# A change to a kernel

A Trainium2 kernel in raw Bass. Each change is traced through the code before it is run; then its result is given, and at the end why.

## The inputs

From the reference program:

~~~python
kernel_name = 'mk_cond_seq_d2_seqx_r4_0ddc69'
~~~

The reference program's inputs, by name, type and shape:

~~~text
x: float32 [4, 512, 256]
cond_1024: float32 [4, 256]
L0_cond_ln1_w: float32 [256]
L0_cond_ln1_b: float32 [256]
L0_cond_ln2_w: float32 [256]
L0_cond_ln2_b: float32 [256]
L0_cond_wq: float32 [256, 256]
L0_cond_bq: float32 [256]
L0_cond_wk: float32 [256, 256]
L0_cond_bk: float32 [256]
L0_cond_wv: float32 [256, 256]
L0_cond_bv: float32 [256]
L0_cond_wo: float32 [256, 256]
L0_cond_bo: float32 [256]
L0_cond_wt_attn: float32 [256, 512]
L0_cond_bt_attn: float32 [512]
L0_cond_wt_ffn: float32 [256, 512]
L0_cond_bt_ffn: float32 [512]
L0_cond_w1: float32 [256, 1024]
L0_cond_b1: float32 [1024]
L0_cond_w2: float32 [1024, 256]
L0_cond_b2: float32 [256]
L1_cond_Wm: float32 [256, 1536]
L1_cond_bm: float32 [1536]
L1_cond_Lam_re: float32 [64]
L1_cond_Lam_im: float32 [64]
L1_cond_B_re: float32 [64, 256]
L1_cond_B_im: float32 [64, 256]
L1_cond_C_re: float32 [256, 64]
L1_cond_C_im: float32 [256, 64]
L1_cond_D_diag: float32 [256]
L1_cond_log_step: float32 [64]
L1_cond_Wc: float32 [256, 512]
L1_cond_bc: float32 [512]
L1_cond_W1: float32 [256, 1024]
L1_cond_b1: float32 [1024]
L1_cond_W2: float32 [1024, 256]
L1_cond_b2: float32 [256]
~~~

## The kernel

This version passes the check below. Parts that the changes do not touch are left out, as marked.

~~~python
import math
from contextlib import ExitStack
import concourse.bass as bass
from concourse import mybir
F32 = mybir.dt.float32
F32R = mybir.dt.float32r
I32 = mybir.dt.int32
ALU = mybir.AluOpType
ACT = mybir.ActivationFunctionType
AX_X = mybir.AxisListType.X
P = 128
B, S, D = 4, 512, 256
H, HD = 16, 16
F = 1024
NS = 64
KT = D // P
TT = S // P
FT = F // P
# ... lines 19 to 23 left out
LAG = 6
NMOD = 24
M_SHIFT0, M_SCALE0, M_SHIFT1, M_SCALE1 = 0, 2, 4, 6
M_SHIFT2, M_SCALE2, M_GATE_A, M_SHIFTF, M_SCALEF, M_GATE_F = 8, 10, 12, 14, 16, 18
M_SCALEC, M_SHIFTC = 20, 22
VEC_SIZES = [("ln1_w", 2), ("ln1_b", 2), ("ln2_w", 2), ("ln2_b", 2), ("bq", 2), ("bk", 2), ("bmod", NMOD),
             ("b1_0", FT), ("b1_1", FT), ("d_diag", 2), ("lam_re", 1), ("lam_im", 1), ("log_step", 1)]
VEC = {}
# ... lines 32 to 38 stand in the diff
    if first:
        steps[0] += [("V", 0, 0)]
        steps[1] += [("V", 0, 1), ("Q", 0, 1)]
        steps[2] += [("K", 0, 1)]
# ... lines 43 to 90 left out
def positive(b):
    return not (isinstance(b, int) and b <= 0)
def cond_seq_kernel(nc, x, vecs, cond, wmod, bgate, wqkv, bv, wo, bo, w1_0, w2_0, b2_0,
                    b_st, b_sw, c_st, c_sw, w1_1, w2_1, b2_1, out):
    ctx = ExitStack()
    with ctx:
        def sb(name, shape, dt=F32):
            return ctx.enter_context(nc.sbuf_tensor(name, shape, dt))
        def sem(name):
            return ctx.enter_context(nc.semaphore(name))
        X = sb("X", [P, B * TT, D])
        STK = sb("STK", [P, 2 * H * S], F32R)
        PT = sb("PT", [P, TT * 4 * S])
        SRCQ = sb("SRCQ", [P, 2, 2, S], F32R)
        SRCK = sb("SRCK", [P, 2, 3, S], F32R)
# ... lines 106 to 109 left out
        XN = sb("XN", [P, 2, KT, S], F32R)
        XH = sb("XH", [P, TT, D])
        AO = sb("AO", [P, 6144])
        WO = sb("WO", [P, KT, D])
        VEC_SB = sb("VEC_SB", [P, NVEC])
        COND = sb("COND", [P, KT, B])
# ... lines 116 to 118 left out
        GATE_A = sb("GATE_A", [P, B, D])
        GATE_F = sb("GATE_F", [P, B, D])
        MT = sb("MT", [P, NMOD, B])
        ONE_S = sb("ONE_S", [P, KT, B])
        AB = sb("AB", [P, 4, 2, KT, B])
        DG = sb("DG", [P, KT, B])
        STAT = sb("STAT", [P, TT, 6])
        MV = sb("MV", [P, TT, 2])
        VE = sb("VE", [P, TT])
        RSTD = sb("RSTD", [P, TT])
        MINUS_HALF = sb("MINUS_HALF", [P, TT])
        MX = sb("MX", [P, 2, 4, TT])
# ... lines 131 to 137 stand in the diff
        WMOD = PT[:, 0:2 * NMOD * P].rearrange("p (k n) -> p k n", k=KT)
        WQV = WQ[:, :].rearrange("p (s k n) -> p s k n", s=2, k=KT)
        VS = AO[:, 0:1024].rearrange("p (t n) -> p t n", t=TT)
        VA = AO[:, 1024:3072].rearrange("p (o t h d) -> p o t h d", o=2, t=TT, h=8)
# ... lines 142 to 145 left out
        BG = AO[:, 3072:3584].rearrange("p (g n) -> p g n", g=2)
        ROWS = AO[:, 3584:4096]
        W1P = STK[:, 0:4096].rearrange("p (s k n) -> p s k n", s=2, k=KT)
# ... lines 149 to 158 left out
        TAB_C, TAB_S = AO[:, 0:512], AO[:, 512:1024]
# ... lines 160 to 169 left out
        PS = [ctx.enter_context(nc.psum_tensor(f"bank{i}", [P, 512], F32)) for i in range(4, 8)]
        PS1 = ctx.enter_context(nc.psum_tensor("banks0_3", [P, 4, 512], F32))
        bank = [PS1[:, i, :] for i in range(4)] + [p[:, :] for p in PS]
        PV, MISC = bank[6], bank[7]
        T_BANK, UP_BANK, DOWN_BANK, S5_BANK = 0, 2, 4, 6
# ... lines 175 to 188 left out
        s_x = [sem(f"x_loaded{b}") for b in range(B)]
        s_small = sem("small_loaded")
        s_wq = sem("wqkv_loaded")
        s_wmod_a = sem("wmod_attn_loaded")
        s_wmod_b = sem("wmod_rest_loaded")
        s_rows = sem("rows_loaded")
        s_const_rows = sem("constant_rows_placed")
        s_w1raw = sem("w1_raw_loaded")
        s_w2raw = sem("w2_raw_loaded")
        s_raw1 = sem("block1_raw_loaded")
        s_s5raw = sem("s5_raw_loaded")
        s_out = sem("out_stored")
        ident_ready = sem("ident_ready")
# ... lines 202 to 208 stand in the diff
        xn_hi, xn_ready = sem("xn_hi"), sem("xn_ready")
        misc_full, misc_free = sem("misc_full"), sem("misc_free")
        src_hi, src_dup = sem("src_hi"), sem("src_dup")
        mx_hi = sem("mx_hi")
        stack_ready = [sem(f"stack_ready{h}") for h in range(H)]
        negmax_ready = [sem(f"negmax_ready{q}") for q in range(QUADS)]
        s1_full, s1_free = sem("s1_full"), sem("s1_free")
        s2_full, exp_done = sem("s2_full"), sem("exp_done")
        pv_done, pv_evac = sem("pv_done"), sem("pv_evac")
        va_ready = sem("va_ready")
        rc_ready = sem("rc_ready")
        x_bias = sem("x_bias")
        ffn = {n: sem(f"{n}_ffn") for n in
               ("t_full", "xnf", "up_full", "h_hi", "h_lo", "down_ft", "down_full", "down_free",
                "w1_hi", "w1_lo", "w2_hi", "w2_lo", "gated")}
        gb2_ready = sem("gb2_ready")
        waits_carried = sem("waits_carried")
        s5_tables, s5_inputs = sem("s5_tables"), sem("s5_inputs")
# ... lines 227 to 232 stand in the diff
        FRAMES = LAYERS * B
        W_CHUNKS = 2
        WN = FT // W_CHUNKS
        def ffn_batch(f, layer):
# ... lines 237 to 265 left out
        def ln_xhat_dve(dve, n, b):
            dve.wait_ge(ln_rstd, n + 1)
            for tt in range(TT):
                op = nc.vector.tensor_scalar(XH[:, tt, :], x_tile(b, tt), MV[:, tt, 0:1], RSTD[:, tt:tt + 1],
                                             ALU.subtract, ALU.mult)
            op.then_inc(ln_xhat, 1)
# ... lines 272 to 290 left out
        def _(sp):
# ... lines 292 to 313 left out
            def stack(b, h):
                o, r = h // 8, HD * (h % 8)
                alone(sp, src_dup, b * 2 + (o + 1))
                if positive(b):
                    alone(sp, exp_done, b * 64 + (16 * (h // 4 + 1) - 64))
                nc.sync.dma_start(QS[0:32, h, :].bitcast(F32), SRCQ[r:r + HD, o, :, :].bitcast(F32))\
                    .then_inc(stack_ready[h], 16)
                nc.sync.dma_start(QS[32:64, h, :].bitcast(F32), SRCQ[r:r + HD, o, :, :].bitcast(F32))\
                    .then_inc(stack_ready[h], 16)
                nc.sync.dma_start(KS[0:32, h, :].bitcast(F32), SRCK[r:r + HD, o, 0:2, :].bitcast(F32))\
                    .then_inc(stack_ready[h], 16)
                nc.sync.dma_start(KS[32:64, h, :].bitcast(F32), SRCK[r:r + HD, o, 1:3, :].bitcast(F32))\
                    .then_inc(stack_ready[h], 16)
            def negmax(q, turn):
                alone(sp, misc_free, turn + 1)
                for part, row in ((0, MAX_HI), (1, MAX_LO)):
                    nc.sync.dma_start(QS[row:row + 1, 4 * q:4 * q + 4, :].bitcast(F32),
                                      NEGMX[:, q, part, :].bitcast(F32)).then_inc(negmax_ready[q], 16)
            def frame(b, kind):
                turns = numbered(b, kind)
                for s in range(16):
                    for t, what, _, i in turns[s]:
                        if what == "MX":
                            negmax(i, t)
                    if kind != "tail" and s < 10:
# ... lines 339 to 346 stand in the diff
            frame(B - 1, "last")
            frame(B, "tail")
            sp.wait_ge(ffn["w1_lo"], W_CHUNKS)
            sp.dma_start(WRAW[:, :], w2_0).then_inc(s_w2raw, 16)
            sp.wait_ge(pv_done, 16 * B)
            sp.dma_start(B2_0, b2_0.partition_broadcast(P)).then_inc(s_s5raw, 16)
            sp.dma_start(B2_1, b2_1.partition_broadcast(P)).then_inc(s_s5raw, 16)
            for dst, src in ((B_ST, b_st), (B_SW, b_sw), (C_ST, c_st), (C_SW, c_sw)):
                sp.dma_start(dst, src).then_inc(s_s5raw, 16)
            sp.dma_start(RAW1, w1_1).then_inc(s_raw1, 16)
            sp.dma_start(RAW2, w2_1).then_inc(s_raw1, 16)
            ov = out.rearrange("b (t p) d -> p (b t) d", p=P)
            for b in range(B):
                sp.wait_ge(ffn["down_free"], 2 * (B + b + 1))
                sp.dma_start(ov[:, b * TT:(b + 1) * TT, :], X[:, b * TT:(b + 1) * TT, :]).then_inc(s_out, 16)
            sp.wait_ge(s_out, 16 * B)
        @block.gpsimd
        def _(pool):
# ... lines 365 to 376 left out
            def link(op):
                chain[0] += 1
                op.then_inc(pool_chain, 1)
                pool.wait_ge(pool_chain, chain[0])
            def over_b(name):
                return vecs_of(name).unsqueeze(2).to_broadcast([P, KT, B])
            def mt(t):
                return MT[:, t:t + KT, :]
# ... lines 385 to 387 left out
            def affine(ln, scale, shift, w, bias):
                link(g.tensor_scalar(ONE_S[:, :, :], mt(scale), 1.0, None, ALU.add))
                link(g.tensor_tensor(AB[:, ln, 0, :, :], ONE_S[:, :, :], over_b(w), ALU.mult))
                link(g.tensor_tensor(AB[:, ln, 1, :, :], ONE_S[:, :, :], over_b(bias), ALU.mult))
                return g.tensor_tensor(AB[:, ln, 1, :, :], AB[:, ln, 1, :, :], mt(shift), ALU.add)
            affine(0, M_SCALE0, M_SHIFT0, "ln1_w", "ln1_b").then_inc(ab_ready, 1)
            g.memset(VA[:, :, :, :, HD:2 * HD].rearrange("p o t h d -> p (o t h) d"), 1.0).then_inc(const_ready, 1)
            def dup_turn(t, o):
                alone(pool, misc_free, t + 1)
                g.tensor_copy(SRCK[:, o, 2, :], SRCK[:, o, 0, :].bitcast(F32)).then_inc(src_dup, 1)
# ... lines 398 to 403 left out
            def col(name):
                cols.setdefault(name, len(cols))
                assert len(cols) <= MAG_COL
                return SC[:, cols[name]:cols[name] + 1]
            def ts(dst, src, s1, op0, s2=None, op1=ALU.bypass):
                link(g.tensor_scalar(dst, src, s1, s2, op0, op1) if s2 is not None
                     else g.tensor_scalar(dst, src, s1, None, op0))
            def tt_(dst, a, b_, op):
                link(g.tensor_tensor(dst, a, b_, op))
# ... lines 413 to 432 left out
            def lambda_bar():
                lre, lim = vec("lam_re", 0), vec("lam_im", 0)
                dt, mag, th = col("dt"), col("mag"), col("th")
# ... lines 436 to 439 left out
                n, r, t, r2, si, co = col("n"), col("r"), col("t"), col("r2"), col("si"), col("co")
# ... lines 441 to 465 left out
                sin, cos = col("sin"), col("cos")
                tt_(sin, si, even, ALU.mult)
                tt_(t, co, odd, ALU.mult)
                tt_(sin, sin, t, ALU.add)
                tt_(sin, sin, sg_s, ALU.mult)
                tt_(cos, co, even, ALU.mult)
# ... lines 472 to 478 stand in the diff
                tt_(lb_re, mag, cos, ALU.mult)
                ts(lb_re, lb_re, 1.0, ALU.subtract)
                tt_(lb_im, mag, sin, ALU.mult)
# ... lines 482 to 494 left out
                sgn, nci, scr, s2 = col("sgn"), col("nci"), col("scr"), col("s2")
                link(g.memset(sgn[0:NS, :], 1.0))
                link(g.memset(sgn[NS:P, :], -1.0))
                tt_(nci, sgn, ci, ALU.mult)
# ... lines 499 to 526 stand in the diff
                ts(BB[:, 0, :], B_ST, cr, ALU.mult)
                ts(PART[:, :], B_SW, nci, ALU.mult)
                tt_(BB[:, 0, :], BB[:, 0, :], PART[:, :], ALU.add)
                ts(BB[:, 1, :], B_ST, ci, ALU.mult)
                ts(PART[:, :], B_SW, scr, ALU.mult)
# ... lines 532 to 537 stand in the diff
                    if kind in ("first", "middle") and s == 0:
                        ln_rstd_pool(pool, LN_ATT + 1 + b)
                    for t, what, bb, i in turns[s]:
                        if what == "K":
# ... lines 542 to 546 left out
                            va_fill(1)
                    if kind != "first" and kind != "tail" and s == 1:
                        alone(pool, pv_done, b * 16 - 8)
                        va_fill(0)
# ... lines 551 to 558 stand in the diff
                        if s == 3:
# ... lines 560 to 577 stand in the diff
            frame(B - 1, "last")
            ln_rstd_pool(pool, LN_FFN)
            def gated_weights(j):
                for i in range(2):
# ... lines 582 to 616 left out
        def _(act):
# ... lines 618 to 627 left out
            def turn(t, what, b, i):
                if what == "LT":
                    act.wait_ge(misc_full, t + 1)
                    if positive(b):
                        act.wait_ge(xn_ready, 2 * b + (i - 1))
                    a.activation(XNF[:, i, :], MISC, ACT.Identity, bias=ab(0, 1, i, b), scale=ab(0, 0, i, b))\
                        .then_inc(misc_free, 1)
                if what in ("Q", "K"):
                    act.wait_ge(misc_full, t + 1)
                    if positive(b) and what == "Q":
                        act.wait_ge(s1_full, 32 * b + (16 * i + 10 - 32))
                        for h in range(8 * i + 5, 8 * i + 8):
                            act.wait_ge(stack_ready[h], 64 * b)
                    src, bias = (SRCQ, "bq") if what == "Q" else (SRCK, "bk")
                    a.activation(src[:, i, 0, :], MISC, ACT.Identity, bias=vec(bias, i)).then_inc(src_hi, 1)
                if what == "MX":
                    act.wait_ge(misc_full, t + 1)
                    if positive(b):
                        act.wait_ge(negmax_ready[i], 32 * b)
                    a.activation(NEGMX[:, i, 0, :], MISC[0:16, 0:P], ACT.Copy, scale=-1.0).then_inc(mx_hi, 1)
                if what == "OB":
                    act.wait_ge(misc_full, t + 1)
                    a.activation(OF[:, i, :], MISC, ACT.Copy).then_inc(misc_free, 1)
            act.wait_ge(ab_ready, 1)
# ... lines 652 to 660 stand in the diff
                for j in js:
                    act.wait_ge(s2_full, 4 * g + (j + 1))
                    if j == 0 and not (isinstance(g, int) and g < 4):
                        act.wait_ge(pv_done, g - 3)
                    a.activation(PTV[:, kt, j, :], bank[4 + j % 2], ACT.Exp, scale=SCALE).then_inc(exp_done, 1)
            def xnf_out(f, layer):
                ln, b = (1, 3)[layer], ffn_batch(f, layer)
                for k in range(KT):
                    act.wait_ge(ffn["t_full"], 2 * f + (k + 1))
                    act.wait_ge(xn_ready, 2 * f + (2 * B + k - 1))
                    a.activation(XNF[:, k, :], bank[T_BANK + k], ACT.Identity, bias=ab(ln, 1, k, b),
                                 scale=ab(ln, 0, k, b)).then_inc(ffn["xnf"], 1)
            def frame(b, kind):
                turns = numbered(b, kind)
                for s in range(16 if kind != "tail" else LAG + 1):
# ... lines 676 to 678 left out
                    for one in turns[s][0:1]:
                        turn(*one)
                    if has_p2:
# ... lines 682 to 693 stand in the diff
                frame(b, "middle")
            frame(B - 1, "last")
            frame(B, "tail")
            TAIL = numbered(B, "tail")
# ... lines 698 to 700 left out
            def ffn_frame(f, layer, with_s5, with_next, next_s5):
# ... lines 702 to 704 left out
                for ft in range(FT):
                    act.wait_ge(n["up_full"], FT * f + (ft + 1))
                    if positive(f) or ft >= 2:
                        act.wait_ge(n["h_lo"], FT * f + (ft - 1))
# ... lines 709 to 746 left out
                if isinstance(f, int) and f == 0:
# ... lines 748 to 751 left out
                    a.activation(WB[:, 0, :, :], BBT[:, :, :], ACT.Copy).then_inc(s5["wb_hi"], 1)
            ffn_frames(act, ffn_frame)
        @block.vector
        def _(dve):
# ... lines 756 to 769 stand in the diff
            mt_out(0)
            def turn(t, what, b, i):
                if what == "LT":
                    dve.wait_ge(misc_free, t + 1)
                    xn_split_dve(dve, b, i, XNF, xn_part, xn_hi, xn_ready)
                    return
                dve.wait_ge(misc_full, t + 1)
                if what in ("Q", "K"):
                    src, bias, second = (SRCQ, "bq", 0) if what == "Q" else (SRCK, "bk", 1)
                    dve.wait_ge(src_hi, 4 * b + (2 * i + second + 1))
                    v.scalar_tensor_tensor(src[:, i, 1, :], MISC, vec(bias, i), src[:, i, 0, :].bitcast(F32),
                                           ALU.add, ALU.subtract).then_inc(misc_free, 1)
                if what == "V":
                    if positive(b):
                        dve.wait_ge(va_ready, 2 * b)
                    v.tensor_tensor(VS[:, 2 * i:2 * i + 2, :], MISC.rearrange("p (a n) -> p a n", a=2),
                                    BV[:, :].unsqueeze(1).to_broadcast([P, 2, D]), ALU.add).then_inc(misc_free, 1)
                if what == "MX":
                    dve.wait_ge(mx_hi, QUADS * b + (i + 1))
                    v.scalar_tensor_tensor(NEGMX[:, i, 1, :], MISC[0:16, 0:P], -1.0,
                                           NEGMX[:, i, 0, :].bitcast(F32), ALU.mult, ALU.subtract)\
                        .then_inc(misc_free, 1)
                if what == "OT":
                    o = MISC.rearrange("p (t j c) -> p t j c", t=TT, j=4)
                    v.reciprocal(RC[:, :].rearrange("p (t j) -> p t j", t=TT), o[:, :, :, HD]).then_inc(rc_ready, 1)
                    dve.wait_ge(rc_ready, QUADS * b + (i + 1))
                    v.tensor_tensor(OTK[:, :, 64 * i:64 * i + 64].rearrange("p t (j d) -> p t j d", j=4),
                                    o[:, :, :, 0:HD],
                                    RC[:, :].rearrange("p (t j) -> p t j", t=TT).unsqueeze(3)
                                    .to_broadcast([P, TT, 4, HD]), ALU.mult).then_inc(misc_free, 1)
                if what == "WO":
                    dve.wait_ge(x_bias, b + 1)
                    v.tensor_tensor(x_pair(b, i), x_pair(b, i), MISC.rearrange("p (a n) -> p a n", a=2), ALU.add)\
                        .then_inc(misc_free, 1)
            turn(0, "LT", 0, 0)
            turn(1, "LT", 0, 1)
            turn(2, "Q", 0, 0)
            turn(3, "K", 0, 0)
# ... lines 808 to 819 stand in the diff
                v.reduce_max(MX[:, (s // 4) % 2, s % 4, 2 * half:2 * half + 2], PS1[:, 2 * half:2 * half + 2, :],
                             AX_X).then_inc(s1_free, 1)
            def copy_hi(to, raw):
# ... lines 823 to 825 left out
            def w1_lo(layer, raw, with_hi):
                for c in range(W_CHUNKS):
                    at, k_n = slice(c * WN * P, (c + 1) * WN * P), raw.rearrange("p (k n) -> p k n", k=KT)
                    if with_hi:
                        copy_hi(W1P[:, 0, :, at], k_n[:, :, at]).then_inc(ffn["w1_hi"], 1)
                    dve.wait_ge(ffn["w1_hi"], W_CHUNKS * layer + c + 1)
                    lo_of(W1P[:, 1, :, at], k_n[:, :, at], W1P[:, 0, :, at]).then_inc(ffn["w1_lo"], 1)
            def w2_lo(layer, raw, with_hi):
                for c in range(W_CHUNKS):
                    at, f_n = slice(c * WN, (c + 1) * WN), raw.rearrange("p (f n) -> p f n", f=FT)
                    if with_hi:
                        copy_hi(W2P[:, 0, at, :], f_n[:, at, :]).then_inc(ffn["w2_hi"], 1)
                    dve.wait_ge(ffn["w2_hi"], W_CHUNKS * layer + c + 1)
                    lo_of(W2P[:, 1, at, :], f_n[:, at, :], W2P[:, 0, at, :]).then_inc(ffn["w2_lo"], 1)
            def xn_split(f):
                for k in range(KT):
                    dve.wait_ge(ffn["xnf"], 2 * f + (k + 1))
                    xn_split_dve(dve, f + B, k, XNF, xn_part, xn_hi, xn_ready)
            def frame(b, kind):
                turns = numbered(b, kind)
                for s in range(16 if kind != "tail" else LAG + 1):
# ... lines 847 to 862 left out
                    if kind == "tail" and s == 0:
                        dve.wait_ge(misc_free, turn_base(B))
                        ln_stats_dve(dve, LN_FFN, 0)
                        dve.wait_ge(s_w1raw, 16)
# ... lines 867 to 872 stand in the diff
            frame(B - 1, "last")
# ... lines 874 to 880 stand in the diff
                for one in TAIL[LAG + 1 + ft] if ft < 5 else []:
                    turn(*one)
                if ft == 5:
                    dve.wait_ge(misc_free, ALL_TURNS)
            def s5_step(f, ft):
                j = f - 1
                if ft == 0:
                    dve.wait_ge(ffn["t_full"], 2 * f + 2)
# ... lines 889 to 893 left out
                if ft == 4:
                    dve.wait_ge(s5["bu_full"], 2 * j + 1)
                    v.tensor_tensor(T1, bank[S5_BANK], TAB_C, ALU.mult).then_inc(s5["t1"], 1)
# ... lines 897 to 924 left out
            def ffn_frame(f, layer, with_s5, with_next, next_s5):
# ... lines 926 to 961 left out
                if isinstance(f, int) and f == 0:
                    dve.wait_ge(s5["wb_hi"], 1)
                    lo_of(WB[:, 1, :, :], BBT[:, :, :], WB[:, 0, :, :]).then_inc(s5["wb_lo"], 1)
                    dve.wait_ge(s5_tables, 1)
            ffn_frames(dve, ffn_frame)
        @block.tensor
        def _(pe):
            def mm(out_, lhsT, rhs, start, stop):
                return nc.tensor.matmul(out_, lhsT, rhs, start=start, stop=stop, skip_group_check=True)
            PARTS = ((0, 0), (0, 1), (1, 0))
            def parts(out_, pairs, start=True, stop=True):
                n = 0
                for left, right in pairs:
                    for p, q in PARTS:
# ... lines 976 to 982 stand in the diff
                        j = c // 2
                        op = mm(bank[c % 2][32 * j:32 * j + B, 0:384], COND[:, k, :], WMOD[:, k, 384 * c:384 * (c + 1)],
                                k == 0, k == KT - 1)
                op.then_inc(mrow_mm, 1)
            def mt_transpose(j):
# ... lines 988 to 999 stand in the diff
                if not (isinstance(t, int) and t == 0):
                    pe.wait_ge(misc_free, t)
                if what == "LT":
                    op = ln_transpose_pe(pe, b + LN_ATT, i, MISC)
                if what in ("Q", "K"):
                    pe.wait_ge(xn_ready, 2 * b + 2)
                    c0 = (0 if what == "Q" else D) + P * i
                    op = parts(MISC, [(lambda p, k=k: WQV[:, p, k, c0:c0 + P], lambda q, k=k: XN[:, q, k, :])
                                      for k in range(KT)])
                if what == "V":
                    for one in range(2):
                        at = (2 * i + one) * P
                        op = parts(MISC[:, D * one:D * (one + 1)],
                                   [(lambda p, k=k, at=at: XN[:, p, k, at:at + P], lambda q, k=k: WQV[:, q, k, 2 * D:3 * D])
                                    for k in range(KT)])
                if what == "MX":
                    pe.wait_ge(s1_free, 32 * b + 8 * (i + 1))
                    op = nc.tensor.transpose(MISC[0:16, 0:P], MX[:, i % 2, :, :].rearrange("p j t -> p (j t)"),
                                             IDENT[:, :])
                if what == "OT":
                    pe.wait_ge(pv_evac, QUADS * b + (i + 1))
                    for qt in range(TT):
                        op = nc.tensor.transpose(MISC[:, qt * P:(qt + 1) * P], OR[:, i % 2, qt * P:(qt + 1) * P],
                                                 IDENT[:, :])
                if what == "OB":
                    for qt in range(TT):
                        op = nc.tensor.transpose(MISC[:, qt * P:(qt + 1) * P], OTK[:, qt, i * P:(i + 1) * P],
                                                 IDENT[:, :])
                if what == "WO":
                    for one in range(2):
                        at = (2 * i + one) * P
                        for k in range(KT):
                            op = mm(MISC[:, D * one:D * (one + 1)], OF[:, k, at:at + P], WO[:, k, :],
                                    k == 0, k == KT - 1)
                op.then_inc(misc_full, 1)
            turn(0, "LT", 0, 0)
# ... lines 1036 to 1057 stand in the diff
                n = 32 * b + (2 * s + half)
                if half == 0:
                    pe.wait_ge(stack_ready[s], 64 * b + 64)
# ... lines 1061 to 1066 left out
            def scores_less_max(b, s, j):
# ... lines 1068 to 1070 left out
                if kt == 0 and j == 0:
                    pe.wait_ge(negmax_ready[q], 32 * b + (32 if s >= LAG else 0))
# ... lines 1073 to 1076 left out
            def values(b, s):
# ... lines 1078 to 1080 left out
                if kt == 0:
                    if not (isinstance(g, int) and g == 0):
                        pe.wait_ge(pv_evac, QUADS * b + ((s - LAG - 1) // 4))
                    pe.wait_ge(va_ready, 2 * b + (o + 1 if s > LAG else o - 1))
                pe.wait_ge(exp_done, 4 * g + 4)
                for j in range(4):
# ... lines 1087 to 1092 stand in the diff
            def frame(b, kind):
                turns = numbered(b, kind)
                for s in range(16 if kind != "tail" else LAG + 1):
                    has_p1 = kind != "tail"
# ... lines 1097 to 1105 left out
                        turn(*one)
                    if has_p2:
                        scores_less_max(b, s, 2)
                    if has_p1:
# ... lines 1110 to 1120 stand in the diff
            with pe.Fori(1, B - 1) as b:
                frame(b, "middle")
            frame(B - 1, "last")
# ... lines 1124 to 1137 stand in the diff
                pe.wait_ge(ffn["h_lo"], FT * f + (ft + 1))
                for tt in range(TT):
                    p, one = tt // 2, tt % 2
                    if ft == 0 and one == 0 and positive(f):
                        pe.wait_ge(ffn["down_free"], 2 * f + (p - 1))
# ... lines 1143 to 1145 left out
                    if ft == FT - 1 and one == 1:
                        op.then_inc(ffn["down_full"], 1)
                if ft < FT - 1:
                    op.then_inc(ffn["down_ft"], 1)
            def s5_inputs_pe(j):
                pe.wait_ge(s5["wb_lo"], 1)
                pe.wait_ge(s5["xn_ready"], 2 * j + 2)
                for m in range(2):
                    parts(bank[S5_BANK + m], [(lambda p, k=k: WB[:, p, 2 * m + k, :], lambda q, k=k: XN2[:, k, q, :])
                                              for k in range(KT)]).then_inc(s5["bu_full"], 1)
            def s5_outputs_pe(j):
                pe.wait_ge(s5["wg_lo"], 2 * j + 2)
                pe.wait_ge(s5["cy_lo"], 2 * j + 2)
                for tt in range(TT):
                    at, into = slice(tt * P, (tt + 1) * P), bank[S5_BANK + tt // 2]
# ... lines 1161 to 1163 left out
                    for k in range(KT):
                        op = parts(into[:, c0 + k * P:c0 + (k + 1) * P],
                                   [(lambda p: XN2[:, k, p, at], lambda q: DGP[:, q, k, :])],
                                   start=False, stop=k == KT - 1)
# ... lines 1168 to 1176 stand in the diff
                        down(f, layer, ft - 2)
                    if isinstance(f, int) and f == 0:
                        for one in TAIL[LAG + 1 + ft] if ft < 5 else []:
                            turn(*one)
# ... lines 1181 to 1245 left out
~~~

## The check

Each version is built for the chip and then run in the instruction-level simulator with its race detector on. The run must end, and the outputs must be finite and agree with the reference within bounds. A version can fail by a data race, a semaphore race, a deadlock, NaN or inf, wrong values, a read of memory that it has not written, or a refusal by the build. The simulator fills memory that was never written with NaN and refuses most reads of bytes that still belong to an earlier tile.

## Change 1, to the kernel above

~~~diff
--- before.py
+++ after.py
@@ -32,7 +32,7 @@
 for _name, _n in VEC_SIZES:
     VEC[_name] = sum(VEC[k][1] for k in VEC), _n
 NVEC = sum(n for _, n in VEC_SIZES)
-MAG_COL = 31
+MAG_COL = 63
 def turns_of(kind):
     first, last, tail = kind == "first", kind == "last", kind == "tail"
     steps = {s: [] for s in range(16)}
@@ -131,7 +131,7 @@
         NEGMX = sb("NEGMX", [16, QUADS, 2, P], F32R)
         RC = sb("RC", [P, 16])
         PART = sb("PART", [P, D])
-        SC = sb("SC", [P, 32])
+        SC = sb("SC", [P, MAG_COL + 1])
         QS = STK[0:P2_ROWS, 0:H * S].rearrange("p (h t) -> p h t", h=H)
         KS = STK[0:P2_ROWS, H * S:2 * H * S].rearrange("p (h t) -> p h t", h=H)
         PTV = PT[:, :].rearrange("p (k j t) -> p k j t", k=TT, j=4)
@@ -202,7 +202,7 @@
         const_ready = sem("const_ready")
         wq_hi, wq_lo = sem("wq_hi"), sem("wq_lo")
         mrow_mm, mrow_out, mt_mm, mt_ready = sem("mrow_mm"), sem("mrow_out"), sem("mt_mm"), sem("mt_ready")
-        gate_mm, gate_ready = sem("gate_mm"), sem("gate_ready")
+        gate_mm, gate_out, gate_ready = sem("gate_mm"), sem("gate_out"), sem("gate_ready")
         ab_ready = sem("ab_ready")
         pool_chain = sem("pool_chain")
         ln_stats, ln_mv, ln_ve, ln_rstd, ln_xhat = (sem(n) for n in ("ln_stats", "ln_mv", "ln_ve", "ln_rstd", "ln_xhat"))
@@ -227,6 +227,9 @@
         s5 = {n: sem(f"{n}_s5") for n in
               ("t_full", "xnf", "xn_hi", "xn_ready", "bu_full", "t1", "t2", "rot", "scan", "cyf", "cy_hi", "cy_lo",
                "wgf", "wg_hi", "wg_lo", "out_full", "out_free", "bb_t", "bbt", "wb_hi", "wb_lo")}
+        GATES = [(gate, gi, tile, 2 * bp, bank[k]) for gate, gi, tile, bp, k in
+                 ((GATE_A, 0, M_GATE_A, 0, 6), (GATE_A, 0, M_GATE_A, 1, 4), (GATE_F, 1, M_GATE_F, 0, 5),
+                  (GATE_F, 1, M_GATE_F, 1, 6))]
         block = ctx.enter_context(nc.Block())
         LN_ATT, LN_FFN = 0, B
         LAYERS = 2
@@ -339,8 +342,18 @@
                         stack(b, 6 + s)
                     if kind in ("first", "middle") and s >= 10:
                         stack(b + 1, s - 10)
+            sp.wait_ge(misc_free, 3)
             for h in range(6):
-                stack(0, h)
+                for row in (0, 32):
+                    sp.dma_start(QS[row:row + 32, h, :].bitcast(F32), SRCQ[HD * h:HD * h + HD, 0, :, :].bitcast(F32))\
+                        .then_inc(stack_ready[h], 16)
+            sp.wait_ge(misc_free, 4)
+            sp.wait_ge(src_dup, 1)
+            for h in range(6):
+                for row, part in ((0, 0), (32, 1)):
+                    sp.dma_start(KS[row:row + 32, h, :].bitcast(F32),
+                                 SRCK[HD * h:HD * h + HD, 0, part:part + 2, :].bitcast(F32))\
+                        .then_inc(stack_ready[h], 16)
             frame(0, "first")
             with sp.Fori(1, B - 1) as b:
                 frame(b, "middle")
@@ -472,7 +485,7 @@
                 tt_(t, si, odd, ALU.mult)
                 tt_(cos, cos, t, ALU.add)
                 tt_(cos, cos, sg_c, ALU.mult)
-            def state_tables():
+            def coefficients():
                 lre, lim = vec("lam_re", 0), vec("lam_im", 0)
                 mag, cos, sin, r2, t = col("mag"), col("cos"), col("sin"), col("r2"), col("t")
                 lb_re, lb_im, cr, ci = col("lb_re"), col("lb_im"), col("cr"), col("ci")
@@ -499,28 +512,35 @@
                 ts(nci, nci, -1.0, ALU.mult)
                 tt_(scr, sgn, cr, ALU.mult)
                 ts(s2, sgn, 2.0, ALU.mult)
+                link(g.tensor_copy(col("cos1"), cos))
+                link(g.tensor_copy(col("sin1"), sin))
+                n_ = 1
+                while 2 * n_ < S:
+                    wc, ws, wc2, ws2 = col(f"cos{n_}"), col(f"sin{n_}"), col(f"cos{2 * n_}"), col(f"sin{2 * n_}")
+                    tt_(t, ws, ws, ALU.mult)
+                    tt_(r2, wc, ws, ALU.mult)
+                    tt_(wc2, wc, wc, ALU.mult)
+                    tt_(wc2, wc2, t, ALU.subtract)
+                    ts(ws2, r2, 2.0, ALU.mult)
+                    n_ *= 2
+                link(g.tensor_copy(SC[:, MAG_COL:MAG_COL + 1], mag))
+            def state_tables():
                 link(g.memset(TAB_C[:, 0:1], 1.0))
                 link(g.memset(TAB_S[:, 0:1], 0.0))
-                wc, ws = col("wc"), col("ws")
-                link(g.tensor_copy(wc, cos))
-                link(g.tensor_copy(ws, sin))
                 n_ = 1
                 while n_ < S:
                     lo, hi = slice(0, n_), slice(n_, 2 * n_)
+                    wc, ws = col(f"cos{n_}"), col(f"sin{n_}")
                     ts(TAB_C[:, hi], TAB_C[:, lo], wc, ALU.mult)
                     ts(PART[:, lo], TAB_S[:, lo], ws, ALU.mult)
                     tt_(TAB_C[:, hi], TAB_C[:, hi], PART[:, lo], ALU.subtract)
                     ts(TAB_S[:, hi], TAB_S[:, lo], wc, ALU.mult)
                     ts(PART[:, lo], TAB_C[:, lo], ws, ALU.mult)
-                    tt_(TAB_S[:, hi], TAB_S[:, hi], PART[:, lo], ALU.add)
-                    if 2 * n_ < S:
-                        tt_(t, ws, ws, ALU.mult)
-                        tt_(r2, wc, ws, ALU.mult)
-                        tt_(wc, wc, wc, ALU.mult)
-                        tt_(wc, wc, t, ALU.subtract)
-                        ts(ws, r2, 2.0, ALU.mult)
+                    op = g.tensor_tensor(TAB_S[:, hi], TAB_S[:, hi], PART[:, lo], ALU.add)
                     n_ *= 2
-                g.tensor_copy(SC[:, MAG_COL:MAG_COL + 1], mag).then_inc(s5_tables, 1)
+                    if n_ < S:
+                        link(op)
+                op.then_inc(s5_tables, 1)
             def state_inputs():
                 cr, ci, nci, scr, s2 = col("cr"), col("ci"), col("nci"), col("scr"), col("s2")
                 pool.wait_ge(s_s5raw, 16 * 6)
@@ -532,6 +552,23 @@
                 g.tensor_tensor(BB[:, 1, :], BB[:, 1, :], PART[:, :], ALU.add).then_inc(s5_inputs, 1)
                 ts(WC[:, 0, :], C_ST, s2, ALU.mult)
                 ts(WC[:, 1, :], C_SW, -2.0, ALU.mult)
+            def other_affines():
+                pool.wait_ge(mt_ready, 4)
+                link(affine(1, M_SCALE1, M_SHIFT1, "ln2_w", "ln2_b"))
+                g.tensor_scalar(AB[:, 2, 0, :, :], mt(M_SCALE2), 1.0, None, ALU.add)
+                g.tensor_copy(AB[:, 2, 1, :, :], mt(M_SHIFT2))
+                g.tensor_tensor(DG[:, :, :], mt(M_GATE_A), over_b("d_diag"), ALU.mult)
+                link(g.tensor_scalar(ONE_S[:, :, :], mt(M_SCALEF), 1.0, None, ALU.add))
+                link(g.tensor_scalar(AB[:, 3, 0, :, :], mt(M_SCALEC), 1.0, None, ALU.add))
+                link(g.tensor_tensor(AB[:, 3, 0, :, :], AB[:, 3, 0, :, :], ONE_S[:, :, :], ALU.mult))
+                link(g.tensor_tensor(AB[:, 3, 1, :, :], mt(M_SHIFTC), ONE_S[:, :, :], ALU.mult))
+                g.tensor_tensor(AB[:, 3, 1, :, :], AB[:, 3, 1, :, :], mt(M_SHIFTF), ALU.add).then_inc(ab_ready, 1)
+            def gate_bias(i):
+                gate, gi, _, b, _ = GATES[i]
+                pool.wait_ge(s_rows, 80)
+                pool.wait_ge(gate_out, i + 1)
+                g.tensor_tensor(gate[:, b:b + 2, :], gate[:, b:b + 2, :], BG[:, gi, :].unsqueeze(1)
+                                .to_broadcast([P, 2, D]), ALU.add).then_inc(gate_ready, 1)
             def frame(b, kind):
                 turns = numbered(b, kind)
                 for s in range(16):
@@ -551,8 +588,13 @@
                     if kind != "first" and kind != "tail" and s == 7:
                         alone(pool, pv_done, b * 16)
                         va_fill(1)
-                    if kind == "first" and s == 7:
+                    if kind == "first" and s == 3:
+                        other_affines()
+                    if kind == "first" and 4 <= s < 8:
+                        gate_bias(s - 4)
+                    if kind == "first" and s == 8:
                         lambda_bar()
+                        coefficients()
                     if kind == "last" and s == 7:
                         state_tables()
                     if kind == "middle" or kind == "last" or kind == "first":
@@ -560,18 +602,6 @@
                             alone(pool, ln_xhat, b + 1)
                             g.tensor_tensor(x_batch(b), x_batch(b), BO[:, :].unsqueeze(1).to_broadcast([P, TT, D]),
                                             ALU.add).then_inc(x_bias, 1)
-            dup_turn(3, 0)
-            pool.wait_ge(s_rows, 80)
-            pool.wait_ge(mt_ready, 4)
-            link(affine(1, M_SCALE1, M_SHIFT1, "ln2_w", "ln2_b"))
-            g.tensor_scalar(AB[:, 2, 0, :, :], mt(M_SCALE2), 1.0, None, ALU.add)
-            g.tensor_copy(AB[:, 2, 1, :, :], mt(M_SHIFT2))
-            g.tensor_tensor(DG[:, :, :], mt(M_GATE_A), over_b("d_diag"), ALU.mult)
-            link(g.tensor_scalar(ONE_S[:, :, :], mt(M_SCALEF), 1.0, None, ALU.add))
-            link(g.tensor_scalar(AB[:, 3, 0, :, :], mt(M_SCALEC), 1.0, None, ALU.add))
-            link(g.tensor_tensor(AB[:, 3, 0, :, :], AB[:, 3, 0, :, :], ONE_S[:, :, :], ALU.mult))
-            link(g.tensor_tensor(AB[:, 3, 1, :, :], mt(M_SHIFTC), ONE_S[:, :, :], ALU.mult))
-            g.tensor_tensor(AB[:, 3, 1, :, :], AB[:, 3, 1, :, :], mt(M_SHIFTF), ALU.add).then_inc(ab_ready, 1)
             frame(0, "first")
             with pool.Fori(1, B - 1) as b:
                 frame(b, "middle")
@@ -652,9 +682,11 @@
             turn(0, "LT", 0, 0)
             turn(1, "LT", 0, 1)
             turn(2, "Q", 0, 0)
-            turn(3, "K", 0, 0)
             act.wait_ge(mrow_mm, 2)
             mrow_out_copies(range(2, 8))
+            turn(3, "K", 0, 0)
+            act.wait_ge(src_hi, 2)
+            a.activation(SRCK[:, 0, 2, :], SRCK[:, 0, 0, :].bitcast(F32), ACT.Copy).then_inc(src_dup, 1)
             def exps(b, s, js):
                 g = 16 * b + (s - LAG)
                 kt = (s - LAG) % 4
@@ -682,12 +714,19 @@
                         exps(b, s, (2, 3))
                     for one in turns[s][1:]:
                         turn(*one)
+                    if kind == "first" and s < len(GATES):
+                        gate, _, _, b_, from_bank = GATES[s]
+                        act.wait_ge(gate_mm, s + 1)
+                        a.activation(gate[:, b_:b_ + 2, :], from_bank.rearrange("p (a n) -> p a n", a=2), ACT.Copy)\
+                            .then_inc(gate_out, 1)
                     done = s - LAG - 1
                     if (kind != "first" or done >= 0) and (kind != "tail" or done < 0) and done % 4 == 3:
                         q = (done // 4) % 4
                         act.wait_ge(pv_done, 16 * b + (done + 1))
+                        if kind == "first":
+                            act.wait_ge(gate_ready, len(GATES))
                         a.activation(OR[:, q % 2, :], PV, ACT.Copy).then_inc(pv_evac, 1)
-                    if kind == "tail" and s == LAG:
+                    if kind == "tail" and s == 3:
                         xnf_out(0, 0)
             frame(0, "first")
             with act.Fori(1, B - 1) as b:
@@ -756,14 +795,14 @@
             v = nc.vector
             dve.wait_ge(s_x[0], 16)
             ln_stats_dve(dve, LN_ATT, 0)
+            ln_xhat_dve(dve, LN_ATT, 0)
             dve.wait_ge(wq_hi, 1)
             v.tensor_tensor(WQ[:, 1536:3072], WRAW[:, 0:1536], WQ[:, 0:1536].bitcast(F32), ALU.subtract)\
                 .then_inc(wq_lo, 1)
-            ln_xhat_dve(dve, LN_ATT, 0)
             def mt_out(j):
                 t0, t1 = 6 * j, 6 * j + 6
                 dve.wait_ge(mt_mm, j + 1)
-                v.tensor_tensor(MT[:, t0:t1, :], bank[2 + j][:, t0 * B:t1 * B].rearrange("p (t b) -> p t b", b=B),
+                v.tensor_tensor(MT[:, t0:t1, :], bank[3 + j][:, t0 * B:t1 * B].rearrange("p (t b) -> p t b", b=B),
                                 VEC_SB[:, VEC["bmod"][0] + t0:VEC["bmod"][0] + t1].unsqueeze(2)
                                 .to_broadcast([P, t1 - t0, B]), ALU.add).then_inc(mt_ready, 1)
             dve.wait_ge(s_small, 32)
@@ -808,12 +847,6 @@
             for j in range(1, 4):
                 mt_out(j)
             dve.wait_ge(s_rows, 80)
-            for gi, gate in enumerate((GATE_A, GATE_F)):
-                for bp in range(2):
-                    dve.wait_ge(gate_mm, 2 * gi + bp + 1)
-                    v.tensor_tensor(gate[:, 2 * bp:2 * bp + 2, :],
-                                    bank[(2 * gi + bp)].rearrange("p (a n) -> p a n", a=2),
-                                    BG[:, gi, :].unsqueeze(1).to_broadcast([P, 2, D]), ALU.add).then_inc(gate_ready, 1)
             def row_max(b, s, half):
                 n = 32 * b + (2 * s + half)
                 dve.wait_ge(s1_full, n + 1)
@@ -867,6 +900,8 @@
                         dve.wait_ge(exp_done, 64 * (B - 1) + 32)
                         w1_lo(0, WRAW[:, :], True)
                         ln_xhat_dve(dve, LN_FFN, 0)
+                    if kind == "tail" and s == 3:
+                        xn_split(0)
             frame(0, "first")
             with dve.Fori(1, B - 1) as b:
                 frame(b, "middle")
@@ -874,7 +909,6 @@
             frame(B, "tail")
             dve.wait_ge(s_w2raw, 16)
             w2_lo(0, WRAW[:, :], True)
-            xn_split(0)
             TAIL = numbered(B, "tail")
             mag = SC[:, MAG_COL:MAG_COL + 1]
             def tail_hook(ft):
@@ -976,7 +1010,6 @@
                         op = mm(out_, left(p), right(q), start and n == 0, stop and n == 3 * len(pairs) - 1)
                         n += 1
                 return op
-            pe.wait_ge(ident_ready, 1)
             def mrow(chunks):
                 for k in range(KT):
                     for c in chunks:
@@ -988,12 +1021,13 @@
                 for t in range(6 * j, 6 * j + 6):
                     c = t // 3
                     rows = slice(32 * j, 32 * j + B)
-                    op = nc.tensor.transpose(bank[2 + j][:, t * B:(t + 1) * B],
+                    op = nc.tensor.transpose(bank[3 + j][:, t * B:(t + 1) * B],
                                              MROW[rows, c % 2, P * (t % 3):P * (t % 3 + 1)], IDENT[rows, rows])
                 op.then_inc(mt_mm, 1)
             pe.wait_ge(s_small, 32)
             pe.wait_ge(s_wmod_a, 16)
             mrow((0, 1))
+            pe.wait_ge(ident_ready, 1)
             pe.wait_ge(mrow_out, 1)
             mt_transpose(0)
             def turn(t, what, b, i):
@@ -1036,22 +1070,24 @@
             turn(1, "LT", 0, 1)
             pe.wait_ge(wq_lo, 1)
             turn(2, "Q", 0, 0)
-            turn(3, "K", 0, 0)
             pe.wait_ge(s_wmod_b, 16)
             mrow(range(2, 8))
+            turn(3, "K", 0, 0)
             pe.wait_ge(mrow_out, 2)
             for j in range(1, 4):
                 mt_transpose(j)
             pe.wait_ge(mt_ready, 4)
-            for gi, tile in enumerate((M_GATE_A, M_GATE_F)):
-                for bp in range(2):
-                    for one in range(2):
-                        for k in range(KT):
-                            op = mm(bank[2 * gi + bp][:, D * one:D * (one + 1)],
-                                    COND[:, k, 2 * bp + one:2 * bp + one + 1].to_broadcast([P, P]),
-                                    WMOD[:, k, tile * P:tile * P + D], k == 0, k == KT - 1)
-                    op.then_inc(gate_mm, 1)
-            pe.wait_ge(gate_ready, 4)
+            def gate_product(i):
+                _, _, tile, b, into = GATES[i]
+                if i == 3:
+                    pe.wait_ge(gate_out, 1)
+                for one in range(2):
+                    for k in range(KT):
+                        op = mm(into[:, D * one:D * (one + 1)],
+                                COND[:, k, b + one:b + one + 1].to_broadcast([P, P]),
+                                WMOD[:, k, tile * P:tile * P + D], k == 0, k == KT - 1)
+                op.then_inc(gate_mm, 1)
+            gate_product(0)
             pe.wait_ge(s_const_rows, 64)
             pe.wait_ge(s_rows, 80)
             def scores_for_max(b, s, half):
@@ -1087,6 +1123,16 @@
                     op = mm(PV[32 * j:32 * (j + 1), :], VA[:, o, kt, 4 * (q % 2) + j, :], PTV[:, kt, j, :],
                             kt == 0, kt == TT - 1)
                 op.then_inc(pv_done, 1)
+            def up(f, layer, ft):
+                if isinstance(f, int) and f == 0 and ft == 0:
+                    pe.wait_ge(xn_ready, 2 * B + 2)
+                if isinstance(f, int) and f % B == 0 and ft % WN == 0:
+                    pe.wait_ge(ffn["w1_lo"], W_CHUNKS * layer + ft // WN + 1)
+                if positive(f) or ft >= 2:
+                    pe.wait_ge(ffn["h_hi"], FT * f + (ft - 1))
+                parts(bank[UP_BANK + ft % 2], [(lambda p, k=k: W1P[:, p, k, ft * P:(ft + 1) * P],
+                                                lambda q, k=k: XN[:, q, k, :]) for k in range(KT)])\
+                    .then_inc(ffn["up_full"], 1)
             def transpose_norm(n, full):
                 for k in range(KT):
                     ln_transpose_pe(pe, n, k, bank[T_BANK + k]).then_inc(full, 1)
@@ -1110,11 +1156,15 @@
                         scores_for_max(b, s, 1)
                     if has_p2:
                         scores_less_max(b, s, 3)
+                    if kind == "first" and 1 <= s < len(GATES):
+                        gate_product(s)
+                    if kind == "tail" and s >= LAG - 1:
+                        up(0, 0, s - (LAG - 1))
                     if has_pv:
                         values(b, s)
                     for one in turns[s][1:]:
                         turn(*one)
-                    if kind == "tail" and s == 4:
+                    if kind == "tail" and s == 2:
                         pe.wait_ge(s1_free, 2 * H * B)
                         transpose_norm(LN_FFN, ffn["t_full"])
             frame(0, "first")
@@ -1124,14 +1174,6 @@
             frame(B, "tail")
             TAIL = numbered(B, "tail")
             pe.wait_ge(exp_done, 4 * H * B)
-            def up(f, layer, ft):
-                if isinstance(f, int) and f % B == 0 and ft % WN == 0:
-                    pe.wait_ge(ffn["w1_lo"], W_CHUNKS * layer + ft // WN + 1)
-                if positive(f) or ft >= 2:
-                    pe.wait_ge(ffn["h_hi"], FT * f + (ft - 1))
-                parts(bank[UP_BANK + ft % 2], [(lambda p, k=k: W1P[:, p, k, ft * P:(ft + 1) * P],
-                                                lambda q, k=k: XN[:, q, k, :]) for k in range(KT)])\
-                    .then_inc(ffn["up_full"], 1)
             def down(f, layer, ft):
                 if isinstance(f, int) and f % B == 0 and ft % WN == 0:
                     pe.wait_ge(ffn["w2_lo"], W_CHUNKS * layer + ft // WN + 1)
@@ -1168,9 +1210,11 @@
                     if tt % 2 == 1:
                         op.then_inc(s5["out_full"], 1)
             def ffn_frame(f, layer, with_s5, with_next, next_s5):
-                pe.wait_ge(xn_ready, 2 * f + (2 * B + 2))
+                if positive(f):
+                    pe.wait_ge(xn_ready, 2 * f + (2 * B + 2))
                 for ft in range(FT):
-                    up(f, layer, ft)
+                    if positive(f) or ft >= 2:
+                        up(f, layer, ft)
                     if with_s5 and ft == 4:
                         s5_inputs_pe(f - 1)
                     if ft >= 2:
~~~

### Trace

1. Hunks in order.
 - MAG_COL 31→63; SC 32→64 columns (+128 bytes per partition).
 - New semaphore gate_out; new list GATES using banks 6, 4, 5, 6.
 - SP prelude stacks split: Q DMAs after misc_free 3, K DMAs after misc_free 4 and src_dup 1.
 - state_tables split into coefficients (SC) and tables (TAB_C, TAB_S, PART).
 - Pool: other_affines at first s=3, gate_bias at s=4..7, lambda_bar and coefficients at s=8; prelude block and dup_turn(3,0) removed.
 - ACT: mrow copies before turn 3, ACT writes SRCK part 2, gate copies at s=0..3, a gate_ready wait before OR, xnf_out(0,0) at tail s=3.
 - DVE: ln_xhat before wq_lo, mt_out from bank 3+j, gate adds removed, xn_split(0) at tail s=3.
 - PE: ident_ready later, mrow before turn 3, mt_transpose to 3+j, gate_product, `up` in the tail at s=5 and 6, transpose_norm at s=2.

2. SC columns. The coefficient loop runs n_=1,2,...,128; the last trip writes cos256, and 2*256=512 stops it. state_tables reads cos1..cos256, so all nine pairs exist. The old set passed an assert at 31, loses wc and ws, and gains 18: at most 47 ≤ 63. Every coefficient write, the MAG_COL copy included, is linked. DVE reads MAG_COL after `dve.wait_ge(s5_tables, 1)`, and the Pool copy precedes that increment. On the last table trip n_ becomes 512, so the op is not linked and carries s5_tables itself. PART[:, 0:256] fits.

3. SP prelude. Does misc_free 3 cover SRCQ? Turns 0 and 1 are freed by ACT, turn 2 by DVE after src_hi 1, so both hi and lo are written. PE starts turn t only after misc_free t, so the counts are serial. The K DMAs read parts 0:2 and 1:3; part 1 comes with misc_free 4, part 2 with src_dup 1. Each stack_ready[h] still gets 2+2 DMAs, 64, matching `64 * b + 64`.

4. src_dup now has two incrementers. Can Pool's count arrive before ACT's? Pool's first dup is K(0,1) at s=2, which waits misc_free t+1 with t at least 7. That turn's DVE part waits src_hi 4, an ACT activation queued behind the ACT copy; the Trainium skill gives ScalarE a strict FIFO. ACT's first increment therefore precedes Pool's. ACT's own read of SRCK waits `src_hi, 2`, its second increment, so the same-engine read is covered.

5. Prelude order. PE: mrow(2..7), then K; ACT: the mrow copies, then K; DVE: Q, K, then mt_out(1..3). ACT needs mrow_mm 2 from PE, which does not need K first. PE's K needs misc_free 3 from DVE's Q. No cycle. IDENT is first used by mt_transpose(0), behind the moved wait; other transposes are later. mrow uses plain matmuls.

6. Banks 3..6 for mt_transpose: PE and DVE both use 3+j. j=3 lands in bank 6, and PE waits mt_ready 4 before gate_product(0) writes bank 6. Scores write banks 0..3 at s=0 without the old gate_ready wait. Who still reads those? Banks 0 and 1 were read by ACT's mrow copies, covered by mrow_out 2; bank 3 by DVE, covered by mt_ready 4. No gate now lies there.

7. Gates. Trip 0: PE bank 6, gate_mm 1, ACT copies at s=0, gate_out 1. Trip 1: bank 4 at s=1; PE issues it before turns[1][1:], and ACT handles Q(0,1) and then waits gate_mm 2, so neither blocks the other. Trip 3: PE waits gate_out 1 before reusing bank 6. Does scores_less_max at s=6 overwrite bank 4 or 5 unread? It waits negmax_ready[0]=32, which goes through SP, DVE's misc_free and ACT's mx_hi. MX needs s1_free 8, the row maxima through s=3, so PE cannot have issued it before s=3, and ACT's copies at s=1 and 2 precede it. Bank 6 meets `values` at s=7, which waits exp_done 4, after ACT's s=3 copy.

8. WMOD lies in PT, and the products at s=1..3 read it during the frame. The first PTV write is an exp behind s2_full, issued on PE after those products. Ordered.

9. Pool's gate_bias waits s_rows and gate_out i+1, and BG is AO[3072:3584]. Where OR lies is left out, but ACT's new `act.wait_ge(gate_ready, len(GATES))` before the first OR copy at s=10 covers an overlap. Pool reaches gate_bias(3) at s=7 without needing ACT past s=3 for gates, so this wait ends.

10. Removing Pool's early s_rows wait: is the BO add at s=3 exposed, one step before gate_bias? Pool first does K(0,1) at s=2 and waits its misc_free. DVE gives that after its retained `dve.wait_ge(s_rows, 80)`. Should BO come under s_rows, it is covered transitively. AB 1..3 and DG move to s=3; gate_ready follows them on Pool and ACT waits for it in the first frame, long before xnf_out(0,0).

11. Tail. PE at s=2 waits s1_free 128, then transposes into banks 0 and 1; XH needs DVE's s=0 work, which waits misc_free turn_base(B) and exp_done 224, both from earlier frames. ACT xnf_out at s=3 needs t_full 1, 2 and xn_ready 7, 8; four batches gave 8. DVE xn_split(0) at s=3 needs xnf 1, 2. PE `up` at s=5 waits xn_ready 10 and w1_lo 1. The chain is acyclic.

12. `up` at s=5 and 6 now precedes values(5) and values(6), so up_full no longer implies that PTV is finished. Could ACT's hidden-layer writes, if aliased to PT, hit a live read? At tail s=6, done=-1 and -1%4==3, so ACT waits pv_done 64 before entering ffn_frame. All values are then complete, and DVE's h_lo follows h_hi. Closed there.

13. Frame 0 skips ft 0 and 1, so up_full still totals 8; UP banks 2 and 3 are free after s1_free 128, and h_hi is first needed at ft=2. W1P occupies QS heads 0..7, whose last reads lie behind exp_done 224.

14. Forecast. Each moved producer keeps a wait that reaches its reader. The riskiest new access is the early `up` against PTV reads, closed by `act.wait_ge(pv_done, 16 * b + (done + 1))`; next come banks 4 and 5, closed by the negmax chain. Left-out aliases in AO and STK remain the residual doubt. The change is expected to pass.

Verdict before the run: it passes the check (chance of passing: 82 in 100).

### Result

The version failed with a data race.

~~~text
RaceCondition: Single-core race (core 0)
WRITE(AO) without proper synchronization with prior op READ(AO) which is Pool instruction #221, but this WRITE is only synchronized with Pool instructions through #220.
Prior Instruction I-908 :  PL TensorCopy wait:S[pv_done]>=40 out=[dt.float32@AO_set+1024:[[6144, 128], [32, 8], [1, 16]]] in=[dt.float32@AO_set:[[6144, 128], [1, 128]]] 
Current Instruction I-919 :  PL Memset out=[dt.float32@AO_set:[[6144, 128], [1, 1]]] mode=Const constant=1065353216  update:S[pool_chain]++1
~~~

## Trying a fix

The message names two Pool instructions. #221 (I-908), behind pv_done>=40, reads AO columns 0 to 127; 40 is `b * 16 - 8` at b=3, so it belongs to `va_fill(0)` in the last frame and reads VS. I-919 is `link(g.memset(TAB_C[:, 0:1], 1.0))`, which writes AO column 0, with Pool's own work known finished only through #220. The old state_tables first ran linked coefficient operations; each pool_chain wait also covered the earlier fills. Moving them into `coefficients` at s=8 of the first frame left this memset first. A repair needs a Pool wait on both last-frame fills: `va_fill(1)` at s=7 likely reads VS too. PE's waits on va_ready imply two increments per batch, so 2 * B covers all. No second such slip shows: other_affines, coefficients and state_inputs start on other storage or after linked work.

~~~diff
--- before.py
+++ after.py
@@ -526,4 +526,5 @@
                 link(g.tensor_copy(SC[:, MAG_COL:MAG_COL + 1], mag))
             def state_tables():
+                pool.wait_ge(va_ready, 2 * B)
                 link(g.memset(TAB_C[:, 0:1], 1.0))
                 link(g.memset(TAB_S[:, 0:1], 0.0))
~~~

The eighth va_ready increment likely rides on the last copy of `va_fill(1)`, printed just before `state_tables()` at s=7, so the wait ends without later work and orders both fills before either memset. The links order the rest. The new risk is the count, inferred from PE's waits because the body of va_fill is left out. The moved tail work, `xnf_out`, `xn_split` and `up`, comes later and may hide a second fault behind left-out aliases. Chance of passing: 77 in 100.

The patched version passed the check.

The pass confirms that a Pool wait on `va_ready` before the first table memset closes the reported race, and that the tail work passes this check; the patched version was not run on a chip. The wait cures the fault for the check with a real ordering. It gives up only the overlap of that memset with unfinished fills. The fill's body is left out. The message prints one of its copies, and the increment was inferred. The try's claim that a repair needs a wait on both fills goes further than the printed lines show: the first memset writes only AO column 0, the reported read is by `va_fill(0)`, and the memset's own link then covers earlier Pool work for the writes that follow.

## Why change 1 failed

Between two Pool instructions the check accepts a write only if a wait or an explicit drain covers the earlier read of the same bytes; that it asks for synchronization between two Pool instructions too comes from its message. Before the change, the self-waiting coefficient arithmetic at the head of `state_tables` gave that cover. Both operands start at partition 0, so one Q7 core owns each partition in both, and the Trainium skill's GPSIMD page says that a core finishes its share before starting the next instruction.

On a chip. Only the checker objects to this; by the code and the pages no harm to the result on a chip follows (not run).

The trace in hindsight. Step 2 went wrong by omission. It checked the SC columns and the end of the block, but never asked what preceded the first memset on Pool or who last read those AO bytes.

The printed lines pointed to it, although the body of `va_fill` is left out: `VS = AO[:, 0:1024]` against `TAB_C, TAB_S = AO[:, 0:512], AO[:, 512:1024]`, and at s == 7 of the last frame `va_fill(1)` directly before `state_tables()`.

Step 14's "Each moved producer keeps a wait that reaches its reader" looks only at reads after writes and so misses a write after a read. Its "The change is expected to pass" is false, and its residual doubt about left-out AO aliases missed an alias that is printed. Step 2's nine cosine and sine pairs and its bound of 47 columns do recount correctly.

To carry over. When a run of self-waiting Pool ops is moved away, check what its waits also covered: the next Pool write to a reused buffer needs a wait, direct or through later work, or an explicit drain before it, that covers earlier Pool accesses to those bytes under any alias, because this checker does not accept Pool's queue order.
